# Attention heads issued two at a time, with the per-step order of the PE, ACT and DVE streams rearranged around the pairs

A Trainium2 kernel in raw Bass, reviewed for correctness before it was run.

## The reference

~~~python
import numpy as np
import jax
import jax.numpy as jnp
def _softmax(x, axis=-1):
    return jax.nn.softmax(x, axis=axis)
def _gelu(x):
    return jax.nn.gelu(x, approximate=True)
def _silu(x):
    return jax.nn.silu(x)
def _sigmoid(x):
    return jax.nn.sigmoid(x)
def _layernorm(x, axis=-1, eps=1e-05):
    m = jnp.mean(x, axis=axis, keepdims=True)
    v = jnp.var(x, axis=axis, keepdims=True)
    return (x - m) / jnp.sqrt(v + eps)
def _scatter_add(tgt, idx, src, axis=0):
    return tgt.at[idx].add(src)
def _segment_sum(src, seg, n):
    return jax.ops.segment_sum(src, seg, n)
kernel_name = 'mk_flamingo_gated_d1_seqx_r2_db0393'
def setup_inputs(seed: int=0):
    np.random.seed(seed)
    _w = jnp.asarray
    def _rec_inputs():
        import jax
        import jax.numpy as jnp
        _rk = jax.random.key(seed)
        x = -0.0002928 + 1 * jax.random.normal(jax.random.fold_in(_rk, 1), (16, 256, 512), jnp.float32)
        _lenS = 256 - jax.random.randint(jax.random.fold_in(_rk, 7), (16,), 0, max(1, 256 // 4) + 1, jnp.int32)
        _lenS2 = 256 - jax.random.randint(jax.random.fold_in(_rk, 8), (16,), 0, max(1, 256 // 4) + 1, jnp.int32)
        _ctx_1024P = jax.random.normal(jax.random.fold_in(_rk, 11), (16, 16, 512), jnp.float32)
        _ctx_1024c = jax.random.dirichlet(jax.random.fold_in(_rk, 511), 0.3 * jnp.ones((16,), jnp.float32), (16, 256))
        _ctx_1024t = jnp.einsum('bsk,bkd->bsd', _ctx_1024c, _ctx_1024P)
        _ctx_1024t = _ctx_1024t * jax.lax.rsqrt(jnp.mean(jnp.square(_ctx_1024t)) + 1e-12) * 0.953939
        ctx_1024 = -1.39393e-06 + 0.999914 * (_ctx_1024t + 0.3 * jax.random.normal(jax.random.fold_in(_rk, 611), (16, 256, 512), jnp.float32))
        _g = jax.random.normal(jax.random.fold_in(_rk, 9001), (2, 1), jnp.float32)
        _g = jnp.sign(_g) * jnp.maximum(jnp.abs(_g), 1.0) + (_g == 0) * 1.0
        g_xattn = _g[0]
        g_ffn = _g[1]
        return (x, ctx_1024, g_xattn, g_ffn)
    x, ctx_1024, g_xattn, g_ffn = _rec_inputs()
    def _L0_xattn_setup():
        import jax, jax.numpy as jnp
        import numpy as np
        B, S, D, NH = (2, 1024, 512, 8)
        DH = D // NH
        EPS = 1e-06
        LN_EPS = 1e-05
        def _mlstm_cell(q, k, v, igate_w, igate_b, fgate_w, fgate_b, ln_scale):
            Slen = q.shape[0]
            ifg = jnp.concatenate([q, k, v], axis=-1)
            ig = (ifg @ igate_w.T + igate_b).T
            fg = (ifg @ fgate_w.T + fgate_b).T
            qh = q.reshape(Slen, NH, DH).transpose(1, 0, 2)
            kh = k.reshape(Slen, NH, DH).transpose(1, 0, 2)
            vh = v.reshape(Slen, NH, DH).transpose(1, 0, 2)
            log_f = jax.nn.log_sigmoid(fg)
            cs = jnp.cumsum(log_f, axis=1)
            fg_mat = cs[:, :, None] - cs[:, None, :]
            mask = jnp.tril(jnp.ones((Slen, Slen), dtype=bool))
            log_fg_mat = jnp.where(mask, fg_mat, -jnp.inf)
            log_D = log_fg_mat + ig[:, None, :]
            max_log_D = jnp.max(log_D, axis=-1, keepdims=True)
            D_mat = jnp.exp(log_D - max_log_D)
            qk = jnp.einsum('hsd,htd->hst', qh, kh) / np.sqrt(DH)
            C = qk * D_mat
            normalizer = jnp.maximum(jnp.abs(C.sum(axis=-1, keepdims=True)), jnp.exp(-max_log_D))
            h = jnp.einsum('hst,htd->hsd', C / (normalizer + EPS), vh)
            h = h.transpose(1, 0, 2).reshape(Slen, D)
            mu = h.mean(axis=-1, keepdims=True)
            var = h.var(axis=-1, keepdims=True)
            return (h - mu) / jnp.sqrt(var + LN_EPS) * ln_scale
        key = jax.random.key(seed)
        ks = jax.random.split(key, 8)
        rnd = lambda k, sh, s=1.0: jax.random.normal(k, sh, dtype=jnp.float32) * s
        return {'q': rnd(ks[0], (B, S, D)), 'k': rnd(ks[1], (B, S, D)), 'v': rnd(ks[2], (B, S, D)), 'igate_w': rnd(ks[3], (NH, 3 * D), 0.02), 'igate_b': jnp.linspace(3.0, 6.0, NH, dtype=jnp.float32), 'fgate_w': rnd(ks[4], (NH, 3 * D), 0.02), 'fgate_b': rnd(ks[5], (NH,), 0.3162278), 'ln_scale': jnp.ones((D,), dtype=jnp.float32)}
    _L0_xattn_all = _L0_xattn_setup()
    _L0_xattn_in = {k: v for k, v in _L0_xattn_all.items() if k in ('igate_w', 'igate_b', 'fgate_w', 'fgate_b', 'ln_scale')}
    del _L0_xattn_all
    def _L0_ffn_setup():
        import jax, jax.numpy as jnp
        import numpy as np
        H = 512
        I = 256
        E = 16
        K = 2
        N_SHARED = 2
        IS = I * N_SHARED
        B, S = (2, 1024)
        key = jax.random.key(seed)
        ks = jax.random.split(key, 9)
        sc = 0.02
        return {'hidden_states': jax.random.normal(ks[0], (B, S, H), jnp.float32), 'router_w': jax.random.normal(ks[1], (E, H), jnp.float32) * sc, 'expert_gate': jax.random.normal(ks[2], (E, H, I), jnp.float32) * sc, 'expert_up': jax.random.normal(ks[3], (E, H, I), jnp.float32) * sc, 'expert_down': jax.random.normal(ks[4], (E, I, H), jnp.float32) * sc, 'shared_gate': jax.random.normal(ks[5], (H, IS), jnp.float32) * sc, 'shared_up': jax.random.normal(ks[6], (H, IS), jnp.float32) * sc, 'shared_down': jax.random.normal(ks[7], (IS, H), jnp.float32) * sc}
    _L0_ffn_all = _L0_ffn_setup()
    _L0_ffn_in = {k: v for k, v in _L0_ffn_all.items() if k in ('router_w', 'expert_gate', 'expert_up', 'expert_down', 'shared_gate', 'shared_up', 'shared_down')}
    del _L0_ffn_all
    return {'x': x, 'ctx_1024': ctx_1024, 'g_xattn': g_xattn, 'g_ffn': g_ffn, 'L0_xattn_igate_w': _L0_xattn_in['igate_w'], 'L0_xattn_igate_b': _L0_xattn_in['igate_b'], 'L0_xattn_fgate_w': _L0_xattn_in['fgate_w'], 'L0_xattn_fgate_b': _L0_xattn_in['fgate_b'], 'L0_xattn_ln_scale': _L0_xattn_in['ln_scale'], 'L0_ffn_router_w': _L0_ffn_in['router_w'], 'L0_ffn_expert_gate': _L0_ffn_in['expert_gate'], 'L0_ffn_expert_up': _L0_ffn_in['expert_up'], 'L0_ffn_expert_down': _L0_ffn_in['expert_down'], 'L0_ffn_shared_gate': _L0_ffn_in['shared_gate'], 'L0_ffn_shared_up': _L0_ffn_in['shared_up'], 'L0_ffn_shared_down': _L0_ffn_in['shared_down']}
def reference(x, ctx_1024, g_xattn, g_ffn, L0_xattn_igate_w, L0_xattn_igate_b, L0_xattn_fgate_w, L0_xattn_fgate_b, L0_xattn_ln_scale, L0_ffn_router_w, L0_ffn_expert_gate, L0_ffn_expert_up, L0_ffn_expert_down, L0_ffn_shared_gate, L0_ffn_shared_up, L0_ffn_shared_down):
    import jax
    import jax.numpy as jnp
    def _L0_xattn_ref(q, k, v, igate_w, igate_b, fgate_w, fgate_b, ln_scale):
        import jax, jax.numpy as jnp
        import numpy as np
        B, S, D, NH = (2, 1024, 512, 8)
        DH = D // NH
        EPS = 1e-06
        LN_EPS = 1e-05
        def _mlstm_cell(q, k, v, igate_w, igate_b, fgate_w, fgate_b, ln_scale):
            Slen = q.shape[0]
            ifg = jnp.concatenate([q, k, v], axis=-1)
            ig = (ifg @ igate_w.T + igate_b).T
            fg = (ifg @ fgate_w.T + fgate_b).T
            qh = q.reshape(Slen, NH, DH).transpose(1, 0, 2)
            kh = k.reshape(Slen, NH, DH).transpose(1, 0, 2)
            vh = v.reshape(Slen, NH, DH).transpose(1, 0, 2)
            log_f = jax.nn.log_sigmoid(fg)
            cs = jnp.cumsum(log_f, axis=1)
            fg_mat = cs[:, :, None] - cs[:, None, :]
            mask = jnp.tril(jnp.ones((Slen, Slen), dtype=bool))
            log_fg_mat = jnp.where(mask, fg_mat, -jnp.inf)
            log_D = log_fg_mat + ig[:, None, :]
            max_log_D = jnp.max(log_D, axis=-1, keepdims=True)
            D_mat = jnp.exp(log_D - max_log_D)
            qk = jnp.einsum('hsd,htd->hst', qh, kh) / np.sqrt(DH)
            C = qk * D_mat
            normalizer = jnp.maximum(jnp.abs(C.sum(axis=-1, keepdims=True)), jnp.exp(-max_log_D))
            h = jnp.einsum('hst,htd->hsd', C / (normalizer + EPS), vh)
            h = h.transpose(1, 0, 2).reshape(Slen, D)
            mu = h.mean(axis=-1, keepdims=True)
            var = h.var(axis=-1, keepdims=True)
            return (h - mu) / jnp.sqrt(var + LN_EPS) * ln_scale
        return jax.vmap(lambda qq, kk, vv: _mlstm_cell(qq, kk, vv, igate_w, igate_b, fgate_w, fgate_b, ln_scale))(q, k, v)
    def _L0_ffn_ref(hidden_states, router_w, expert_gate, expert_up, expert_down, shared_gate, shared_up, shared_down):
        import jax, jax.numpy as jnp
        import numpy as np
        H = 512
        I = 256
        E = 16
        K = 2
        N_SHARED = 2
        IS = I * N_SHARED
        B, S = (2, 1024)
        orig_shape = hidden_states.shape
        x = hidden_states.reshape(-1, H)
        T = x.shape[0]
        scores = jax.nn.softmax(x @ router_w.T, axis=-1)
        topk_w, topk_idx = jax.lax.top_k(scores, K)
        topk_w = topk_w / jnp.sum(topk_w, axis=-1, keepdims=True)
        gates = jnp.zeros((T, E), x.dtype).at[jnp.arange(T)[:, None], topk_idx].add(topk_w)
        g = jnp.einsum('th,ehi->tei', x, expert_gate)
        u = jnp.einsum('th,ehi->tei', x, expert_up)
        a = jax.nn.silu(g) * u
        y = jnp.einsum('tei,eih,te->th', a, expert_down, gates)
        s = jax.nn.silu(x @ shared_gate) * (x @ shared_up) @ shared_down
        return (y + s).reshape(orig_shape)
    x = x + jnp.tanh(g_xattn[0]) * _L0_xattn_ref(_layernorm(x, axis=-1), ctx_1024, ctx_1024, L0_xattn_igate_w, L0_xattn_igate_b, L0_xattn_fgate_w, L0_xattn_fgate_b, L0_xattn_ln_scale)
    x = x + jnp.tanh(g_ffn[0]) * _L0_ffn_ref(_layernorm(x, axis=-1), L0_ffn_router_w, L0_ffn_expert_gate, L0_ffn_expert_up, L0_ffn_expert_down, L0_ffn_shared_gate, L0_ffn_shared_up, L0_ffn_shared_down)
    return x
_drawn_inputs = setup_inputs
def setup_inputs(seed=0):
    import zlib
    import numpy as np
    out = dict(_drawn_inputs(seed))
    spreads = {'L0_xattn_ln_scale': (1.0, 0.2)}
    factors = {'L0_ffn_router_w': 3.532,
     'L0_ffn_expert_gate': 3.369,
     'L0_ffn_expert_up': 3.306,
     'L0_ffn_expert_down': 3.306}
    for name, (base, spread) in spreads.items():
        noise = np.random.default_rng([zlib.crc32(name.encode()), seed]).standard_normal(out[name].shape)
        drawn = base * np.exp(spread * noise) if base else spread * noise
        out[name] = jnp.asarray(drawn.astype(out[name].dtype))
    for name, factor in factors.items():
        out[name] = (out[name] * factor).astype(out[name].dtype)
    return out
~~~

## The kernel before

This version passed the check below.

Parts that the change does not touch are left out, as marked.

~~~python
from contextlib import ExitStack
import concourse.bass as bass
from concourse import mybir
F32 = mybir.dt.float32
F32R = mybir.dt.float32r
BF16 = mybir.dt.bfloat16
I32 = mybir.dt.int32
U32 = mybir.dt.uint32
ALU = mybir.AluOpType
ACT = mybir.ActivationFunctionType
AX_X = mybir.AxisListType.X
P = 128
B, S, D = 16, 256, 512
NH, DH = 8, 64
E, I = 16, 256
IS = 512
PARTS = ((0, 0), (0, 1), (1, 0))
FG = 32
TOPK = 2
T = B * S
ST = S // P
NT = T // P
DC = D // P
IC = I // P
SC = IS // P
LN_EPS = 1e-5
NORM_EPS = 1e-6
QK_SCALE = DH ** -0.5
MASK = 1e30
CAP = T + P
DUMP = E * CAP
TILES = (T * TOPK + E * (P - 1)) // P
TILES += TILES % 2
RING = 2
XRING = 4
TRI = S + P
VW = DH + 1
# ... lines 38 to 53 left out
def flamingo_kernel(nc, x, ctx_in, g_xattn, g_ffn, igate_w, igate_b, fgate_w, fgate_b, ln_scale,
# ... lines 55 to 59 left out
    routed_x = nc.dram_tensor("routed_x", (DUMP + P, D), F32).ap()
    routed_y = nc.dram_tensor("routed_y", (TILES * P, D), F32).ap()
    with ExitStack() as stack:
        def sb(name, shape, dt=F32):
            return stack.enter_context(nc.sbuf_tensor(name, shape, dt))
        def event(name, per=1, start=0):
            return Event(stack.enter_context(nc.semaphore(name)), per, start)
        bank = [stack.enter_context(nc.psum_tensor(f"bank{n}", [P, 512], F32)) for n in range(8)]
        TP, SM, MB, QK, HO, FF = bank[0], bank[1], bank[2:4], bank[4:6], bank[6], bank[7]
        GU = [FF, TP, FF, FF]
# ... lines 70 to 87 left out
        EW = DC * 2 * I + IC * D
# ... lines 89 to 290 left out
        N_SMALL = 8
        N_SHARED = 3
# ... lines 293 to 296 left out
        def _(sp):
# ... lines 298 to 309 left out
            sp.wait_ge(shared_in.sem, shared_in.upto(0))
            def load_next(b, more=True):
                sp.wait_ge(ctxT_made.sem, ctxT_made.upto(b.n - 2))
                apart(sp)
# ... lines 314 to 316 left out
                if more:
                    sp.wait_ge(x_in[b.par].sem, x_in[b.par].upto(b.half))
                    apart(sp)
                    load_x(b + 2)
# ... lines 321 to 354 left out
        def _(pool):
# ... lines 356 to 403 left out
            def values(b):
                pool.wait_ge(c_in[b.par].sem, c_in[b.par].upto(b.half))
                pool.wait_ge(pv_made.sem, pv_made.upto(b.n - 2))
                apart(pool)
# ... lines 408 to 451 left out
            def step(t, ahead=True, front=True, attend=True, route=True, rest=True):
                N, F, A, G, H = t + 2, t + 1, t, t + -1, t + -2
# ... lines 454 to 545 left out
        def _(act):
# ... lines 547 to 557 left out
            for to, of in small:
                act.dma_start(to, of).then_inc(small_in.sem, 16)
            for k, of in enumerate((shared_gate, shared_up, shared_down)):
                to = sh_in[:, k * DC * D:(k + 1) * DC * D].rearrange("p (c i) -> p c i", c=DC)
                act.dma_start(to, of.rearrange("(c p) i -> p c i", p=P)).then_inc(weights_in.sem, 16)
# ... lines 563 to 566 left out
            def turn_ctx(b, j):
                act.wait_ge(ctx_turned.sem, ctx_turned.upto(b.n, j + 1))
                act.wait_ge(qk_made.sem, qk_made.upto(b.n - 2))
                turn_out(j, ctxT[:, b.par]).then_inc(ctxT_made.sem, 1)
            def turn_x(b, j):
                act.wait_ge(xn_turned.sem, xn_turned.upto(b.n, j + 1))
                turn_out(j, xnT[:, b.par]).then_inc(xnT_made.sem, 1)
            def turn(b, j):
                act.wait_ge(x2_turned.sem, x2_turned.upto(b.n, j + 1))
                act.wait_ge(sh_made.sem, sh_made.upto(b.n - 1))
                turn_out(j, x2nT[:, 0]).then_inc(x2nT_made.sem, 1)
            def log_gates(b):
                act.wait_ge(f_abs_made.sem, f_abs_made.upto(b.n))
                s.activation(f_row[FG:, :], f_row[FG:, :], ACT.Exp, scale=-1.0).then_inc(f_exp_made.sem, 1)
                act.wait_ge(f_exp_made.sem, f_exp_made.upto(b.n))
                s.activation(f_row[FG:, :], f_row[FG:, :], ACT.Ln, bias=1.0).then_inc(f_ln_made.sem, 1)
            def columns(b):
                act.wait_ge(key_made.sem, key_made.upto(b.n))
                act.wait_ge(heads_made.sem, heads_made.upto(b.n - 2))
                s.activation(norm_floor[:, b.par], max_log[:, :, :], ACT.Exp, scale=-1.0
                             ).then_inc(floor_made.sem, 1)
            def head(b, h):
                act.wait_ge(key_made.sem, key_made.upto(b.n))
                act.wait_ge(max_spread.sem, max_spread.upto(b.n, h + 1))
                act.wait_ge(c_made.sem, c_made.upto(b.n, h - 1))
                k = h % 2
                s.activation(decay[:, k, 0:S], MB[k][:, 0:S], ACT.Exp,
                             bias=key_log[:, b.par, 0, h:h + 1], scale=-1.0)
                s.activation(decay[:, k, S:TRI], MB[k][:, S:TRI], ACT.Exp,
                             bias=key_log[:, b.par, 1, h:h + 1], scale=-1.0).then_inc(decay_made.sem, 1)
            def top(b):
                act.wait_ge(gap_made.sem, gap_made.upto(b.n))
                s.activation(gap_exp[:, :], gap[:, :], ACT.Exp).then_inc(gap_exp_made.sem, 1)
            def shared(b, m):
                act.wait_ge(sh_made.sem, sh_made.upto(b.n, m + 1))
                act.wait_ge(sh_silu_made.sem, sh_silu_made.upto(b.n, m))
                s.activation(silu_t[:, :], GU[m][:, 0:S], ACT.Tanh, scale=0.5).then_inc(sh_tanh_made.sem, 1)
            def keep(b, m):
                act.wait_ge(sh_act_made.sem, sh_act_made.upto(b.n, m + 1))
                act.wait_ge(sh_down_made.sem, sh_down_made.upto(b.n - 1))
                s.copy(sh_actT[:, 0, m, :], sh_act[:, m % 2, :]).then_inc(sh_hi_made.sem, 1)
            def pad_rows():
                act.wait_ge(pads_made.sem, pads_made.upto(0))
                with act.Fori(E // 2, 3 * E // 4) as e:
                    row = act.value_load(pad_tab[0:1, bass.ds(e, 1)], min_val=0, max_val=DUMP - P)
                    act.dma_start(routed_x[bass.ds(row, P), :], zeros[:, :]).then_inc(padded.sem, 16)
            def step(t, front=True, attend=True, route=True, rest=True):
                F, A, G, H = t + 1, t, t + -1, t + -2
                if attend:
                    head(A, 0)
                if rest:
                    keep(H, 1)
                    shared(H, 2)
                if attend:
                    head(A, 1)
                if front:
                    turn_ctx(F, 0)
                if rest:
                    keep(H, 2)
                    shared(H, 3)
                if attend:
                    head(A, 2)
                if front:
                    turn_ctx(F, 1)
                if rest:
                    keep(H, 3)
                if attend:
                    head(A, 3)
                if front:
                    turn_x(F, 0)
                if attend:
                    head(A, 4)
                if front:
                    turn_x(F, 1)
                if rest and route:
                    top(H)
                if attend:
                    head(A, 5)
                if route:
                    turn(G, 0)
                if attend:
                    head(A, 6)
                if route:
                    turn(G, 1)
                if attend:
                    head(A, 7)
                if front:
                    log_gates(F)
                if route:
                    shared(G, 0)
                    keep(G, 0)
                    shared(G, 1)
                if front:
                    columns(F)
            def drain(G, H):
                keep(H, 1)
                shared(H, 2)
                keep(H, 2)
                top(H)
                shared(H, 3)
                keep(H, 3)
                turn(G, 0)
                turn(G, 1)
                top(G)
                shared(G, 0)
                keep(G, 0)
                shared(G, 1)
            step(Item(0, -1), attend=False, route=False, rest=False)
            step(Item(0, 0), route=False, rest=False)
# ... lines 676 to 696 left out
            def copy_y(t):
                act.wait_ge(y_made.sem, y_made.upto(t.n))
                act.wait_ge(y_stored[t.par].sem, y_stored[t.par].upto(t.half - 1))
                s.copy(y_out[:, t.par, :], bank[5 + t.par][:, :]).then_inc(y_copied.sem, 1)
            def store_y(t):
                act.wait_ge(y_copied.sem, y_copied.upto(t.n))
                apart(act)
                act.dma_start(routed_y[bass.ds(t.n * P, P), :], y_out[:, t.par, :]
                              ).then_inc(y_stored[t.par].sem, 16)
            def expert_step(t, before=True, ahead2=True, ahead1=True):
                if ahead2:
                    copy_x(t + 2)
# ... lines 709 to 725 left out
        def _(pe):
            mm, tr = nc.tensor.matmul, nc.tensor.transpose
            pe.wait_ge(pool_const.sem, FIRST_CONSTS)
            pe.wait_ge(small_in.sem, small_in.upto(N_SMALL - 1))
            for c in range(3 * DC):
                tr(SM[:, c * 16:(c + 1) * 16], gate_rows[:, c * P:(c + 1) * P], ident[0:2 * NH, 0:2 * NH])
            for c in range(DC):
                last = tr(SM[:, (3 * DC + c) * 16:(3 * DC + c + 1) * 16],
                          router_rows[:, c * P:(c + 1) * P], ident[0:E, 0:E])
            last.then_inc(wT_made.sem, 1)
            pe.wait_ge(wT_copied.sem, 7)
            def turn_tile(src):
                for c in range(DC):
                    last = tr(TP[:, c * P:(c + 1) * P], src[:, c * P:(c + 1) * P], ident[:, :])
                return last
            def turn(b, j, front):
                pe.wait_ge(x2n_made.sem, x2n_made.upto(b.n, j + 1))
                pe.wait_ge(x2lo_made.sem, x2lo_made.upto(b.n, j))
# ... lines 744 to 748 left out
            def turn_ctx(b, j):
                pe.wait_ge(c_in[b.par].sem, c_in[b.par].upto(b.half))
                pe.wait_ge(ctxT_made.sem, ctxT_made.upto(b.n, j))
                pe.wait_ge(xnT_made.sem, xnT_made.upto(b.n - 1))
# ... lines 753 to 758 left out
                pe.wait_ge(xnT_made.sem, xnT_made.upto(b.n, j))
                turn_tile(xn[:, :]).then_inc(xn_turned.sem, 1)
            def gates_pe(b):
                pe.wait_ge(xnT_made.sem, xnT_made.upto(b.n))
                pe.wait_ge(ctxT_made.sem, ctxT_made.upto(b.n))
                pe.wait_ge(key_made.sem, key_made.upto(b.n - 1))
                for c in range(2 * DC):
                    src = (xnT if c < DC else ctxT)[:, b.par, c % DC, :]
                    last = mm(SM[0:FG + NH, 0:S], gate_wT[:, c, :], src, start=(c == 0), stop=(c == 2 * DC - 1))
                last.then_inc(gates_made.sem, 1)
            def columns(b, route):
                pe.wait_ge(pool_const.sem, POOL_CONSTS)
                pe.wait_ge(row_step.sem, row_step.upto(b.n, 5))
                if route:
                    pe.wait_ge(logits_made.sem, logits_made.upto(b.n - 2))
                else:
                    pe.wait_ge(gates_read.sem, gates_read.upto(b.n))
                apart(pe)
                for j in range(ST):
                    last = tr(row_columns[:, j, :], key_max[:, j * P:(j + 1) * P], ident[0:FG + NH, 0:FG + NH])
                last.then_inc(columns_turned.sem, 1)
            def head(b, h):
                k = h % 2
                rows = slice(DH * (h % 2), DH * (h % 2) + DH)
                c = h // 2
                pe.wait_ge(xnT_made.sem, xnT_made.upto(b.n))
                pe.wait_ge(ctxT_made.sem, ctxT_made.upto(b.n))
                pe.wait_ge(row_step.sem, row_step.upto(b.n))
                pe.wait_ge(c_made.sem, c_made.upto(b.n, h - 1))
                pe.wait_ge(decay_made.sem, decay_made.upto(b.n, h - 1))
                mm(QK[k][:, 0:S], ctxT[rows, b.par, c, 0:P], xnT[rows, b.par, c, 0:S],
                   start=True, stop=True)
                mm(QK[k][:, S:TRI], ctxT[rows, b.par, c, P:S], xnT[rows, b.par, c, P:S],
                   start=True, stop=True).then_inc(qk_made.sem, 1)
                for at, n in ((0, S), (S, P)):
                    mm(MB[k][:, at:at + n], head_sel[0:96, h, :], max_parts[0:96, b.par, S - n:S],
                       start=True, stop=False)
                    last = mm(MB[k][:, at:at + P], identb[:, :], mask_b[:, :], start=False, stop=True)
                last.then_inc(max_spread.sem, 1)
            def pv(b, h):
                k = h % 2
                pe.wait_ge(c_made.sem, c_made.upto(b.n, h + 1))
                pe.wait_ge(v_made.sem, v_made.upto(b.n))
                if h % 2 == 0:
                    pe.wait_ge(heads_made.sem, heads_made.upto(b.n, h // 2))
                r = 2 * k * VW
                mm(HO[:, r:r + VW], cmat[:, k, 0:P], v_aug[:, b.par, 0, h, :], start=True, stop=True)
                mm(HO[:, r + VW:r + 2 * VW], cmat[:, k, P:S], v_aug[:, b.par, 0, h, :],
                   start=True, stop=False)
                mm(HO[:, r + VW:r + 2 * VW], cmat[:, k, S:TRI], v_aug[:, b.par, 1, h, :],
                   start=False, stop=True).then_inc(pv_made.sem, 1)
            def rank(b, front, attend):
                pe.wait_ge(chosen_made.sem, chosen_made.upto(b.n, 2))
                if front:
                    pe.wait_ge(gates_read.sem, gates_read.upto(b.n + 3))
                elif attend:
                    pe.wait_ge(key_made.sem, key_made.upto(b.n + 2))
                mm(SM[:, 0:E], before_b[:, :], chosen[:, 0, :], start=True, stop=False)
                mm(SM[:, 0:E], ones_b[:, :], taken[:, b.par, :], start=False, stop=True)
                mm(SM[:, E:2 * E], before_b[:, :], chosen[:, 1, :], start=True, stop=False)
                mm(SM[:, E:2 * E], ones_b[:, :], taken_mid[:, :], start=False, stop=True
                   ).then_inc(ranks_made.sem, 1)
            def router(b, front):
# ... lines 822 to 825 left out
                for c in range(DC):
                    for p, (w_part, x_part) in enumerate(PARTS):
                        last = mm(SM[:, 0:S], router_wT[:, w_part, c, :], x2nT[:, x_part, c, :],
                                  start=(c + p == 0), stop=(c == DC - 1 and p == 2))
                last.then_inc(router_made.sem, 1)
            def logits_pe(b):
                pe.wait_ge(logit_row_made.sem, logit_row_made.upto(b.n))
                apart(pe)
                for j in range(ST):
                    last = tr(SM[:, j * E:(j + 1) * E], logit_row[:, j * P:(j + 1) * P], ident[0:E, 0:E])
                last.then_inc(logits_turned.sem, 1)
            def shared(b, m):
                pe.wait_ge(shared_in.sem, shared_in.upto(0))
# ... lines 839 to 841 left out
                elif m > 1:
                    pe.wait_ge(sh_act_made.sem, sh_act_made.upto(b.n, 1 if m == 2 else 3))
                for at, w in ((0, sh_gate), (S, sh_up)):
                    for c in range(DC):
                        for p, (w_part, x_part) in enumerate(PARTS):
                            last = mm(GU[m][:, at:at + S], w[:, w_part, c, m * P:(m + 1) * P], x2nT[:, x_part, c, :],
                                      start=(c + p == 0), stop=(c == DC - 1 and p == 2))
                last.then_inc(sh_made.sem, 1)
            def shared_down(b, j):
                pe.wait_ge(sh_act_made.sem, sh_act_made.upto(b.n))
                if j:
                    pe.wait_ge(base_made.sem, base_made.upto(b.n, j))
                for m in range(SC):
                    pe.wait_ge(sh_lo_made.sem, sh_lo_made.upto(b.n, m + 1))
                    for p, (w_part, x_part) in enumerate(PARTS):
                        last = mm(FF[:, :], sh_actT[:, x_part, m, j * P:(j + 1) * P], sh_down[:, w_part, m, :],
                                  start=(m + p == 0), stop=(m == SC - 1 and p == 2))
                last.then_inc(sh_down_made.sem, 1)
            def count_rows(b):
                pe.wait_ge(chosen_made.sem, chosen_made.upto(B - 1))
                pe.wait_ge(place_step.sem, place_step.upto(B - 1, 1))
                mm(SM[:, 0:E], ones_b[:, :], taken[:, B % 2, :], start=True, stop=True).then_inc(counts_made.sem, 1)
            def step(t, front=True, attend=True, route=True, rest=True):
                F, A, G, H = t + 1, t, t + -1, t + -2
                if attend:
                    head(A, 0)
                if rest:
                    shared(H, 2)
                if attend:
                    head(A, 1)
                    pv(A, 0)
                if front:
                    turn_ctx(F, 0)
                if rest:
                    shared(H, 3)
                if attend:
                    head(A, 2)
                    pv(A, 1)
                if front:
                    turn_ctx(F, 1)
                if rest:
                    shared_down(H, 0)
                if attend:
                    head(A, 3)
                if front:
                    turn_x(F, 0)
                if attend:
                    pv(A, 2)
                    head(A, 4)
                if front:
                    turn_x(F, 1)
                if attend:
                    pv(A, 3)
                if rest:
                    shared_down(H, 1)
                if front:
                    gates_pe(F)
                if attend:
                    head(A, 5)
                if route:
                    turn(G, 0, front)
                if attend:
                    pv(A, 4)
                    head(A, 6)
                if route:
                    turn(G, 1, front)
                if rest and route:
                    rank(H, front, attend)
                if attend:
                    pv(A, 5)
                    head(A, 7)
                if route:
                    router(G, front)
                    shared(G, 0)
                    logits_pe(G)
                if attend:
                    pv(A, 6)
                if route:
                    shared(G, 1)
                if front:
                    columns(F, route)
                if attend:
                    pv(A, 7)
            def drain(G, H):
                shared(H, 2)
                shared(H, 3)
                turn(G, 0, False)
                shared_down(H, 0)
                turn(G, 1, False)
                rank(H, False, False)
                router(G, False)
                shared_down(H, 1)
                logits_pe(G)
                rank(G, False, False)
                count_rows(G)
                shared(G, 0)
                shared(G, 1)
            step(Item(0, -1), attend=False, route=False, rest=False)
            step(Item(0, 0), route=False, rest=False)
            step(Item(0, 1), rest=False)
            step(Item(0, 2))
            with pe.Fori(0, (B - 6) // 2) as i:
                step(Item(i, 3))
                step(Item(i, 4))
# ... lines 946 to 953 left out
            def turn_rows(n, t, k):
                pe.wait_ge(xt_in[k].sem, n)
                pe.wait_ge(xt_lo_made.sem, xt_lo_made.upto(t.n - 2))
                for c in range(DC):
                    last = tr(bank[t.par][:, c * P:(c + 1) * P], xt[:, k, c * P:(c + 1) * P], ident[:, :])
                last.then_inc(xt_turned.sem, 1)
            def expert_of(t):
                return pe.value_load(expert_tab[0:1, bass.ds(t.n, 1)], min_val=0, max_val=E - 1)
            def gate_up(t, e, slot):
# ... lines 963 to 965 left out
                for c in range(DC):
                    for p, (w_part, x_part) in enumerate(PARTS):
                        last = mm(bank[2 + t.par][:, :], xtT[:, x_part, t.par, c * P:(c + 1) * P],
                                  w_gu[:, bass.ds(slot, 1), w_part, c, :].rearrange("p a i -> p (a i)"),
                                  start=(c + p == 0), stop=(c == DC - 1 and p == 2))
                last.then_inc(gu_made.sem, 1)
            def turn_act(t):
                pe.wait_ge(act_made.sem, act_made.upto(t.n))
                pe.wait_ge(actT_made.sem, actT_made.upto(t.n - 1))
                for c in range(IC):
                    last = tr(bank[4][:, c * P:(c + 1) * P], act_a[:, t.par, c * P:(c + 1) * P], ident[:, :])
                last.then_inc(act_turned.sem, 1)
            def down(t):
                slot = pe.snap(expert_of(t) % RING)
                pe.wait_ge(actT_made.sem, actT_made.upto(t.n))
                pe.wait_ge(y_copied.sem, y_copied.upto(t.n - 2))
                for c in range(IC):
                    for p, (w_part, x_part) in enumerate(PARTS):
                        last = mm(bank[5 + t.par][:, :], act_aT[:, x_part, t.par, c * P:(c + 1) * P],
                                  w_dn[:, bass.ds(slot, 1), w_part, c, :].rearrange("p a i -> p (a i)"),
                                  start=(c + p == 0), stop=(c == IC - 1 and p == 2))
                last.then_inc(y_made.sem, 1)
            def expert_step(t, k, lap, ahead2=True, ahead1=True):
                if ahead1:
                    e = expert_of(t + 1)
# ... lines 991 to 1011 left out
        def _(dve):
# ... lines 1013 to 1035 left out
            def stats(b):
                dve.wait_ge(x_in[b.par].sem, x_in[b.par].upto(b.half))
                apart(dve)
                for j in range(ST):
# ... lines 1040 to 1045 left out
                v.tensor_scalar(ln_var[:, b.par], ln_mv[:, b.par, :, 1], LN_EPS, None, ALU.add
                                ).then_inc(ln_var_made.sem, 1)
            def norm_front(b, j):
                dve.wait_ge(ln_rstd_made.sem, ln_rstd_made.upto(b.n))
                dve.wait_ge(xn_turned.sem, xn_turned.upto(b.n, j))
                v.tensor_scalar(xn[:, :], base_tile(b, j), ln_mv[:, b.par, j, 0:1], ln_rstd[:, b.par, j:j + 1],
                                ALU.subtract, ALU.mult).then_inc(xn_made.sem, 1)
            def read_gates(b):
                dve.wait_ge(gates_made.sem, gates_made.upto(b.n))
                for k in range(2):
                    rows = slice(k * FG, k * FG + NH)
                    v.tensor_scalar(gates[rows, :], SM[rows, 0:S], gate_bias[rows, :], None, ALU.add
                                    ).then_inc(gates_read.sem, 1)
                dve.wait_ge(gates_read.sem, gates_read.upto(b.n))
                v.scalar_tensor_tensor(f_row[FG:, :], gates[FG:, :], -1.0, gates[FG:, :], ALU.mult, ALU.max
                                       ).then_inc(f_abs_made.sem, 1)
            def rows(b):
                dve.wait_ge(pool_const.sem, POOL_CONSTS)
                dve.wait_ge(f_ln_made.sem, f_ln_made.upto(b.n))
# ... lines 1065 to 1076 left out
                v.tensor_tensor(key_max[FG:, :], max_row[:, :], cum_row[:, :], ALU.add
                                ).then_inc(row_step.sem, 1)
                dve.wait_ge(max_spread.sem, max_spread.upto(b.n - 2))
                v.tensor_copy(max_parts[0:NH, b.par, :], max_row[:, :]).then_inc(row_step.sem, 1)
                dve.wait_ge(row_step.sem, row_step.upto(b.n, 6))
                v.tensor_tensor(max_rest[:, :], max_row[:, :], max_parts[0:NH, b.par, :], ALU.subtract
# ... lines 1083 to 1085 left out
                dve.wait_ge(row_step.sem, row_step.upto(b.n, 8))
                v.tensor_copy(max_parts[32:32 + NH, b.par, :], max_mid[:, :]).then_inc(row_step.sem, 1)
                v.tensor_tensor(max_parts[64:64 + NH, b.par, :], max_rest[:, :], max_mid[:, :],
                                ALU.subtract).then_inc(row_step.sem, 1)
            def columns(b):
                dve.wait_ge(columns_turned.sem, columns_turned.upto(b.n))
                dve.wait_ge(decay_made.sem, decay_made.upto(b.n - 2))
                v.tensor_copy(key_log[:, b.par], row_columns[:, :, 0:NH]).then_inc(key_made.sem, 1)
                v.tensor_copy(max_log[:, :, :], row_columns[:, :, FG:]).then_inc(key_made.sem, 1)
            def head(b, h):
                k = h % 2
                dve.wait_ge(qk_made.sem, qk_made.upto(b.n, h + 1))
                dve.wait_ge(decay_made.sem, decay_made.upto(b.n, h + 1))
                dve.wait_ge(pv_made.sem, pv_made.upto(b.n, h - 1))
                v.scalar_tensor_tensor(cmat[:, k, :], QK[k][:, 0:TRI], QK_SCALE, decay[:, k, :],
                                       ALU.mult, ALU.mult).then_inc(c_made.sem, 1)
            def out_pair(b, q):
                dve.wait_ge(pv_made.sem, pv_made.upto(b.n, 2 * q + 2))
                dve.wait_ge(floor_made.sem, floor_made.upto(b.n))
# ... lines 1105 to 1132 left out
            def center(b):
                for j in range(ST):
                    v.scalar_tensor_tensor(heads[:, j, :], heads[:, j, :], h_mv[:, j, 0:1], ln_row[:, :],
                                           ALU.subtract, ALU.mult).then_inc(post_step.sem, 1)
            def x2_add(b):
                dve.wait_ge(post_step.sem, post_step.upto(b.n, 3 * ST))
                dve.wait_ge(h_rstd_made.sem, h_rstd_made.upto(b.n))
# ... lines 1140 to 1155 left out
            def post_norm(b):
                dve.wait_ge(x2_rstd_made.sem, x2_rstd_made.upto(b.n))
                dve.wait_ge(scattered[b.par].sem, scattered[b.par].upto(b.half - 1))
                for j in range(ST):
                    v.tensor_scalar(x2n[:, b.par, j, :], base_tile(b, j), x2_mv[:, j, 0:1],
# ... lines 1161 to 1168 left out
            def top(b):
# ... lines 1170 to 1206 left out
                v.tensor_copy(all_hot[:, bass.ds(b.n, 1)].rearrange("p a n e -> p (a n e)"),
                              one_hot[:, :, :, :].rearrange("p j k e -> p (j k e)")
                              ).then_inc(route_kept.sem, 1)
            def rank(b):
                dve.wait_ge(ranks_made.sem, ranks_made.upto(b.n))
                v.tensor_tensor(place[:, :, :], SM[:, 0:ST * E].rearrange("p (j n) -> p j n", j=ST),
# ... lines 1213 to 1220 left out
                dve.wait_ge(place_step.sem, place_step.upto(b.n, 3))
                dve.wait_ge(scattered[b.par].sem, scattered[b.par].upto(b.half - 1))
                v.tensor_copy(slot_u[:, b.par, :], slot_f[:, :]).then_inc(slots_made.sem, 1)
                v.tensor_copy(all_slot[:, bass.ds(b.n, 1), :].rearrange("p a n -> p (a n)"), slot_f[:, :]
                              ).then_inc(route_kept.sem, 1)
            def shared(b, m):
# ... lines 1227 to 1231 left out
                v.scalar_tensor_tensor(sh_act[:, m % 2, :], sh_act[:, m % 2, :], 0.5, GU[m][:, S:2 * S],
                                       ALU.mult, ALU.mult).then_inc(sh_act_made.sem, 1)
            def turn(b, j):
                dve.wait_ge(x2nT_made.sem, x2nT_made.upto(b.n, j + 1))
                own = x2nT[:, :, :, j * P:(j + 1) * P]
                v.tensor_tensor(own[:, 1], TP[:, :].rearrange("p (c t) -> p c t", c=DC), own[:, 0], ALU.subtract
                                ).then_inc(x2lo_made.sem, 1)
            def shared_down(b, j):
                dve.wait_ge(sh_down_made.sem, sh_down_made.upto(b.n, j + 1))
                v.scalar_tensor_tensor(base_tile(b, j), FF[:, :], tanh_g[:, 1:2], base_tile(b, j),
                                       ALU.mult, ALU.add
                                       ).then_inc(base_made.sem, 1)
            steps = [0]
            def then(ins):
                steps[0] += 1
                ins.then_inc(table_step.sem, 1)
                dve.wait_ge(table_step.sem, steps[0])
            def count_rows(b):
                then(v.memset(zeros, 0.0))
                dve.wait_ge(counts_made.sem, counts_made.upto(0))
                then(v.tensor_copy(count[:, :], SM[:, 0:E]))
                then(v.tensor_tensor(pad_f[:, :], count[:, :], expert_row[:, :], ALU.add))
                v.tensor_copy(pad_tab[:, :], pad_f[0:1, :]).then_inc(pads_made.sem, 1)
            def step(t, ahead=True, front=True, attend=True, route=True, rest=True):
                N, F, A, G, H = t + 2, t + 1, t, t + -1, t + -2
                if attend:
                    head(A, 0)
                if route:
                    h_stats(G)
                if rest:
                    shared(H, 2)
                if attend:
                    head(A, 1)
                if route:
                    center(G)
                if ahead:
                    stats(N)
                if rest:
                    shared(H, 3)
                if attend:
                    head(A, 2)
                if front:
                    norm_front(F, 0)
                if route:
                    x2_add(G)
                if attend:
                    out_pair(A, 0)
                if rest:
                    shared_down(H, 0)
                if attend:
                    head(A, 3)
                if front:
                    norm_front(F, 1)
                if route:
                    x2_stats(G)
                if attend:
                    head(A, 4)
                    out_pair(A, 1)
                if route:
                    post_norm(G)
                if rest and route:
                    top(H)
                if rest:
                    shared_down(H, 1)
                if attend:
                    head(A, 5)
                if route:
                    turn(G, 0)
                if front:
                    read_gates(F)
                if attend:
                    head(A, 6)
                if route:
                    turn(G, 1)
                if rest and route:
                    rank(H)
                if attend:
                    head(A, 7)
                    out_pair(A, 2)
                if route:
                    router(G)
                if front:
                    rows(F)
                if route:
                    shared(G, 0)
                    keep_logits(G)
                    shared(G, 1)
                if front:
                    columns(F)
                if attend:
                    out_pair(A, 3)
            def drain(G, H):
                h_stats(G)
                shared(H, 2)
                center(G)
                x2_add(G)
                x2_stats(G)
                top(H)
                shared(H, 3)
                post_norm(G)
                turn(G, 0)
                shared_down(H, 0)
                turn(G, 1)
                rank(H)
                router(G)
                shared_down(H, 1)
                keep_logits(G)
                top(G)
                rank(G)
                count_rows(G)
                shared(G, 0)
                shared(G, 1)
# ... lines 1344 to 1396 left out
            def rest_x(t):
                dve.wait_ge(xtT_made.sem, xtT_made.upto(t.n))
                v.tensor_tensor(xtT[:, 1, t.par, :], bank[t.par][:, :], xtT[:, 0, t.par, :], ALU.subtract
                                ).then_inc(xt_lo_made.sem, 1)
            def expert_step(t, ahead2=True, ahead1=True):
                copy_actT(t)
                if ahead2:
# ... lines 1404 to 1427 left out
            weights = all_w[:, :, :].rearrange("p b n -> p (b n)")
            def combine(lap, k, more=True):
                n = lap * 4 + k
                dve.wait_ge(y_got[k].sem, y_got[k].upto(lap))
# ... lines 1432 to 1450 left out
FIRST_CONSTS = 5
POOL_CONSTS = 23
TABLE_STEPS = 17
_INS = ['x', 'ctx_1024', 'g_xattn', 'g_ffn', 'L0_xattn_igate_w', 'L0_xattn_igate_b', 'L0_xattn_fgate_w',
        'L0_xattn_fgate_b', 'L0_xattn_ln_scale', 'L0_ffn_router_w', 'L0_ffn_expert_gate', 'L0_ffn_expert_up',
        'L0_ffn_expert_down', 'L0_ffn_shared_gate', 'L0_ffn_shared_up', 'L0_ffn_shared_down']
_OUTS = [((B, S, D), 'float32')]
def kernel(**inputs):
# ... lines 1459 to 1464 left out
    for name in _INS:
        a = _np.ascontiguousarray(inputs[name])
        arrays[f"in_{name}_dram"] = a
        args.append(nc.dram_tensor(f"in_{name}_dram", a.shape, _mybir.dt.from_np(a.dtype), kind="ExternalInput").ap())
    for i, (shape, dtype) in enumerate(_OUTS):
        dt = _mybir.dt.from_np(_np.dtype(dtype))
        args.append(nc.dram_tensor(f"out_{i}_dram", shape, dt, kind="ExternalOutput").ap())
# ... lines 1472 to 1476 left out
~~~

## The change

The two heads of a pair occupy partitions 0–63 and 64–127 of `ctxT` and `xnT`, so their QK matmuls use different row groups of the PE array and can overlap when issued alternately. `head` on PE becomes `pair(b, q)`, which issues the QK products of both heads interleaved and then both mask/max spreads. The ACT, PE and DVE step functions are re-laid so that heads go in twos, and other items' work fills the gaps between one pair's scores, its PV products and its normalisation. The arithmetic, the buffers and the semaphores stay the same.

~~~diff
--- before.py
+++ after.py
@@ -613,46 +613,41 @@
             def step(t, front=True, attend=True, route=True, rest=True):
                 F, A, G, H = t + 1, t, t + -1, t + -2
                 if attend:
                     head(A, 0)
+                    head(A, 1)
                 if rest:
                     keep(H, 1)
                     shared(H, 2)
-                if attend:
-                    head(A, 1)
                 if front:
                     turn_ctx(F, 0)
+                if attend:
+                    head(A, 2)
+                    head(A, 3)
                 if rest:
                     keep(H, 2)
                     shared(H, 3)
-                if attend:
-                    head(A, 2)
                 if front:
                     turn_ctx(F, 1)
                 if rest:
                     keep(H, 3)
                 if attend:
-                    head(A, 3)
+                    head(A, 4)
+                    head(A, 5)
                 if front:
                     turn_x(F, 0)
-                if attend:
-                    head(A, 4)
-                if front:
                     turn_x(F, 1)
                 if rest and route:
                     top(H)
                 if attend:
-                    head(A, 5)
+                    head(A, 6)
+                    head(A, 7)
                 if route:
                     turn(G, 0)
-                if attend:
-                    head(A, 6)
+                if front:
+                    log_gates(F)
                 if route:
                     turn(G, 1)
-                if attend:
-                    head(A, 7)
-                if front:
-                    log_gates(F)
                 if route:
                     shared(G, 0)
                     keep(G, 0)
                     shared(G, 1)
@@ -776,26 +771,27 @@
                 apart(pe)
                 for j in range(ST):
                     last = tr(row_columns[:, j, :], key_max[:, j * P:(j + 1) * P], ident[0:FG + NH, 0:FG + NH])
                 last.then_inc(columns_turned.sem, 1)
-            def head(b, h):
-                k = h % 2
-                rows = slice(DH * (h % 2), DH * (h % 2) + DH)
-                c = h // 2
+            def pair(b, q):
                 pe.wait_ge(xnT_made.sem, xnT_made.upto(b.n))
                 pe.wait_ge(ctxT_made.sem, ctxT_made.upto(b.n))
                 pe.wait_ge(row_step.sem, row_step.upto(b.n))
-                pe.wait_ge(c_made.sem, c_made.upto(b.n, h - 1))
-                pe.wait_ge(decay_made.sem, decay_made.upto(b.n, h - 1))
-                mm(QK[k][:, 0:S], ctxT[rows, b.par, c, 0:P], xnT[rows, b.par, c, 0:S],
-                   start=True, stop=True)
-                mm(QK[k][:, S:TRI], ctxT[rows, b.par, c, P:S], xnT[rows, b.par, c, P:S],
-                   start=True, stop=True).then_inc(qk_made.sem, 1)
-                for at, n in ((0, S), (S, P)):
-                    mm(MB[k][:, at:at + n], head_sel[0:96, h, :], max_parts[0:96, b.par, S - n:S],
-                       start=True, stop=False)
-                    last = mm(MB[k][:, at:at + P], identb[:, :], mask_b[:, :], start=False, stop=True)
-                last.then_inc(max_spread.sem, 1)
+                pe.wait_ge(c_made.sem, c_made.upto(b.n, 2 * q))
+                pe.wait_ge(decay_made.sem, decay_made.upto(b.n, 2 * q))
+                for at, frm, n in ((0, 0, S), (S, P, P)):
+                    for k in range(2):
+                        half = slice(DH * k, DH * (k + 1))
+                        last = mm(QK[k][:, at:at + n], ctxT[half, b.par, q, frm:frm + P], xnT[half, b.par, q, S - n:S],
+                                  start=True, stop=True)
+                        if at:
+                            last.then_inc(qk_made.sem, 1)
+                for k in range(2):
+                    for at, n in ((0, S), (S, P)):
+                        mm(MB[k][:, at:at + n], head_sel[0:96, 2 * q + k, :], max_parts[0:96, b.par, S - n:S],
+                           start=True, stop=False)
+                        last = mm(MB[k][:, at:at + P], identb[:, :], mask_b[:, :], start=False, stop=True)
+                    last.then_inc(max_spread.sem, 1)
             def pv(b, h):
                 k = h % 2
                 pe.wait_ge(c_made.sem, c_made.upto(b.n, h + 1))
                 pe.wait_ge(v_made.sem, v_made.upto(b.n))
@@ -863,66 +859,57 @@
                 mm(SM[:, 0:E], ones_b[:, :], taken[:, B % 2, :], start=True, stop=True).then_inc(counts_made.sem, 1)
             def step(t, front=True, attend=True, route=True, rest=True):
                 F, A, G, H = t + 1, t, t + -1, t + -2
                 if attend:
-                    head(A, 0)
+                    pair(A, 0)
                 if rest:
                     shared(H, 2)
                 if attend:
-                    head(A, 1)
                     pv(A, 0)
+                    pv(A, 1)
                 if front:
                     turn_ctx(F, 0)
+                if attend:
+                    pair(A, 1)
                 if rest:
                     shared(H, 3)
                 if attend:
-                    head(A, 2)
-                    pv(A, 1)
+                    pv(A, 2)
+                    pv(A, 3)
                 if front:
                     turn_ctx(F, 1)
+                if attend:
+                    pair(A, 2)
                 if rest:
                     shared_down(H, 0)
-                if attend:
-                    head(A, 3)
                 if front:
                     turn_x(F, 0)
                 if attend:
-                    pv(A, 2)
-                    head(A, 4)
+                    pv(A, 4)
+                    pv(A, 5)
                 if front:
                     turn_x(F, 1)
                 if attend:
-                    pv(A, 3)
+                    pair(A, 3)
                 if rest:
                     shared_down(H, 1)
                 if front:
                     gates_pe(F)
                 if attend:
-                    head(A, 5)
+                    pv(A, 6)
+                    pv(A, 7)
                 if route:
                     turn(G, 0, front)
-                if attend:
-                    pv(A, 4)
-                    head(A, 6)
-                if route:
-                    turn(G, 1, front)
                 if rest and route:
                     rank(H, front, attend)
-                if attend:
-                    pv(A, 5)
-                    head(A, 7)
-                if route:
+                if route:
+                    turn(G, 1, front)
                     router(G, front)
                     shared(G, 0)
                     logits_pe(G)
-                if attend:
-                    pv(A, 6)
-                if route:
                     shared(G, 1)
                 if front:
                     columns(F, route)
-                if attend:
-                    pv(A, 7)
             def drain(G, H):
                 shared(H, 2)
                 shared(H, 3)
                 turn(G, 0, False)
@@ -1255,61 +1242,60 @@
             def step(t, ahead=True, front=True, attend=True, route=True, rest=True):
                 N, F, A, G, H = t + 2, t + 1, t, t + -1, t + -2
                 if attend:
                     head(A, 0)
+                    head(A, 1)
                 if route:
                     h_stats(G)
                 if rest:
                     shared(H, 2)
-                if attend:
-                    head(A, 1)
                 if route:
                     center(G)
+                if attend:
+                    out_pair(A, 0)
+                if route:
+                    x2_add(G)
+                if attend:
+                    head(A, 2)
+                    head(A, 3)
                 if ahead:
                     stats(N)
                 if rest:
                     shared(H, 3)
-                if attend:
-                    head(A, 2)
+                if route:
+                    x2_stats(G)
+                if attend:
+                    out_pair(A, 1)
                 if front:
                     norm_front(F, 0)
-                if route:
-                    x2_add(G)
-                if attend:
-                    out_pair(A, 0)
+                if attend:
+                    head(A, 4)
+                    head(A, 5)
+                if route:
+                    post_norm(G)
                 if rest:
                     shared_down(H, 0)
-                if attend:
-                    head(A, 3)
                 if front:
                     norm_front(F, 1)
-                if route:
-                    x2_stats(G)
-                if attend:
-                    head(A, 4)
-                    out_pair(A, 1)
-                if route:
-                    post_norm(G)
+                if attend:
+                    out_pair(A, 2)
                 if rest and route:
                     top(H)
+                if attend:
+                    head(A, 6)
+                    head(A, 7)
                 if rest:
                     shared_down(H, 1)
-                if attend:
-                    head(A, 5)
+                if front:
+                    read_gates(F)
                 if route:
                     turn(G, 0)
-                if front:
-                    read_gates(F)
-                if attend:
-                    head(A, 6)
-                if route:
-                    turn(G, 1)
                 if rest and route:
                     rank(H)
                 if attend:
-                    head(A, 7)
-                    out_pair(A, 2)
-                if route:
+                    out_pair(A, 3)
+                if route:
+                    turn(G, 1)
                     router(G)
                 if front:
                     rows(F)
                 if route:
@@ -1317,10 +1303,8 @@
                     keep_logits(G)
                     shared(G, 1)
                 if front:
                     columns(F)
-                if attend:
-                    out_pair(A, 3)
             def drain(G, H):
                 h_stats(G)
                 shared(H, 2)
                 center(G)
~~~

## The check

The check is the build for the chip, then a run in the instruction-level simulator with its race detector on. The run must end, and the outputs must be finite and agree with the reference within bounds. The ways it can end:

A. it passes
B. a data race: two accesses to the same memory (SBUF, PSUM or DRAM) that nothing orders, a PSUM bank conflict among them
C. a semaphore race: a wait that different increments can meet, or an increment or clear that is not ordered with a wait and can change what the wait sees
D. deadlock or hang: instructions wait on each other for ever, whether the build finds the cycle, the simulator stops, or the run times out
E. NaN or inf turns up in an output or on the way
F. wrong values: finite, but they differ from the reference by more than the check allows
G. a read of memory that was never written or still holds another tile's data, or an access out of bounds
H. the build refuses the kernel: no space, an operand or instruction that the hardware rules do not allow, or a check of the builder such as low-precision accumulation
I. the chip stops the program with an error

## The review, before the run

**`pair` itself.** The slices match the old ones. `at=0` gives `ctxT[..., 0:P]` by `xnT[..., 0:S]`, and `at=S` gives `P:S` by `P:S`. Each QK bank uses 384 of its 512 columns. `qk_made` and `max_spread` each rise twice per pair, so 8 per item, as before.

The waits `c_made.upto(b.n, 2 * q)` and `decay_made.upto(b.n, 2 * q)` cover the readers of both QK banks and both MB banks. The interleaved matmuls target different banks with closed groups. The Trainium skill's TensorE page says matmuls complete in program order, so the increment on the second block covers the first. Safe.

**HO, `cmat`, `decay`.** `pv` of an even head waits `heads_made.upto(b.n, h // 2)`, and `out_pair` waits for both `pv` of its pair. `cmat` is guarded by `pv_made.upto(b.n, h - 1)` and `decay` by `c_made.upto(b.n, h - 1)`. Safe.

**TP, FF, SM banks.** The order on TP is still turn_ctx 0/1, turn_x 0/1, turn 0/1, shared(G,1). FF still runs shared 2, 3, down 0, 1, then shared(G,0). On SM, `rank(H)` now precedes `turn(G, 1)`, but it still follows `gates_pe(F)` under `gates_read.upto(b.n + 3)` and still precedes `router`. Safe.

**Cycles among PE, ACT and DVE.**
- `turn_x(F,0)` on PE needs `norm_front(F,0)`, which DVE runs before head 4.
- `norm_front(F,1)` needs that turn, and PE does not wait for head 6 before it.
- `log_gates(F)` needs `read_gates(F)`, which needs `gates_pe(F)`, issued before `pv(A,6)`.
- `rank(H)` on PE needs `top(H)`, and ACT's part of that follows `turn_x(F,1)`.

No cycle appears in the shown code. The Pool order is hidden. If Pool serves `stats(N)` before the `h_rstd` of G, then moving `stats(N)` behind `x2_add(G)` would block. The old DVE order ran `h_stats(G)` first, so that is unlikely.

**`heads` on DVE: the place of least trust.** `center` works in place on `heads[:, j, :]`. That index has no `b.par`, so there is one copy for all items. `h_stats(G)`, `center(G)` and `x2_add(G)` consume item G = t−1. `out_pair(A, q)` appears to fill two heads' columns for item t and signals `heads_made`.

The old order was `center(G)`, then `x2_add(G)`, then `out_pair(A, 0)`, so the old item was consumed before the first overwrite. The new order is `center(G)`, `out_pair(A, 0)`, `x2_add(G)`. Pair 0 would write columns 0–127 of both row tiles with item t's unnormalised heads. `x2_add` would then read all 512 columns as item t−1.

The waits do not help. `x2_add` waits `post_step.upto(b.n, 3 * ST)`, which `center` reached before `out_pair`, and `h_rstd_made.upto(b.n)`, which depends on `h_stats`. Neither names `heads_made` of item A, so nothing orders `out_pair`'s write with `x2_add`'s read.

Both instructions run on DVE. The skill's VectorE page says back-to-back DVE instructions do not make a read-after-write safe without a semaphore. The kernel follows that rule elsewhere, for example by waiting on `gates_read` before it reads `gates`. The detector should therefore report the pair.

It first happens in `step(Item(0, 1), rest=False)`, where A = 1 and G = 0. That is long before any output can be compared. If same-engine order were accepted, a quarter of the attention output would come from the wrong item, and the result would be wrong but finite. The bodies of `out_pair` and `x2_add` are hidden. A second buffer would clear this, but the unparitied index in `center` argues against a second buffer.

**Other overwrites.** `out_pair(A,1..3)` all come after `x2_add(G)`. `stats(N)` writes the parity whose reader ran in the previous step. Numerics, dtypes and space are unchanged.

Chances: A 12%, B 58%, C 1%, D 8%, E 1%, F 17%, G 1%, H 1%, I 1%.

Forecast: B.

## The result

The version failed with a data race.

~~~text
RaceCondition: Single-core race (core 0)
READ(area0) without proper synchronization with prior op WRITE(area0) which is DVE instruction #99, but this READ is only synchronized with DVE instructions through #98.
Prior Instruction I-6273 : DVE TensorTensor wait:S[norm_step]>=20 out=[dt.float32@area0_set+2048:[[3072, 128], [64, 2], [512, 2], [1, 64]]] in=[dt.float32@bank6_set:[[512, 128], [65, 4], [1, 64]], dt.float32@norm_inv_set:[[4, 128], [1, 4], [0, 64]]] op=AluOpType.mult  update:S[heads_made]++1
Current Instruction I-6276 : DVE TensorScalarPtr wait:S[h_rstd_made]>=1 out=[dt.float32@base_out_set:[[16384, 128], [1, 512]]] in=[dt.float32@area0_set+2048:[[3072, 128], [1, 512]], dt.float32@h_rstd_set:[[2, 128], [1, 1]], dt.float32@base_out_set:[[16384, 128], [1, 512]]] op0=AluOpType.mult reverse0=False op1=AluOpType.add reverse1=False apply_transpose=False is_tensor_scalar_addr=False is_scalar_tensor_tensor=True is_tensor_tensor_scan=False negate_second_output=False  update:S[x2_made]++1
~~~

## The repair

A later version passed the same check. Against the failing version:

~~~diff
--- before.py
+++ after.py
@@ -1244,22 +1244,21 @@
                 if attend:
                     head(A, 0)
                     head(A, 1)
                 if route:
                     h_stats(G)
                 if rest:
                     shared(H, 2)
                 if route:
                     center(G)
+                    x2_add(G)
                 if attend:
                     out_pair(A, 0)
-                if route:
-                    x2_add(G)
                 if attend:
                     head(A, 2)
                     head(A, 3)
                 if ahead:
                     stats(N)
                 if rest:
                     shared(H, 3)
                 if route:
                     x2_stats(G)
~~~

## Why

**The lines.** The change put these calls in the DVE `step` in this order:

`center(G)`, then `out_pair(A, 0)`, then `x2_add(G)`.

All three use `heads`. `center` works in place on `heads[:, j, :]`, an index with no `b.par`, so item G = t−1 and item A = t share one buffer. In the version before, `x2_add(G)` stood ahead of `out_pair(A, 0)`, and item G was consumed before item A began to overwrite it.

**Reading the message.** The prior write is a TensorTensor that multiplies `bank6_set` by `norm_inv_set` and raises `heads_made`. `HO` is `bank[6]`, so this is the write of `out_pair`.

Its output starts at `area0_set+2048`, with 2 blocks at step 64, 2 at step 512 and 64 elements in a row. That is columns 0–127 of both row tiles, which is pair 0.

The current read takes 512 contiguous elements from the same `area0_set+2048`, scales by `h_rstd_set`, adds `base_out_set` and raises `x2_made`. This is `x2_add` on the first row tile. The overlap is columns 0–127.

**Which step.** The read waits `h_rstd_made` >= 1. The write waits `norm_step` >= 20. If each pair raises `norm_step` four times, item 0's four pairs give 16 and the next pair gives 20. That is item 1, pair 0, and so `step(Item(0, 1), rest=False)` with A = 1 and G = 0. The four per pair is inferred, because that part of `out_pair` is left out.

**Why nothing orders them.** The printed waits of `x2_add` are `post_step.upto(b.n, 3 * ST)` and `h_rstd_made.upto(b.n)`. Both concern item G's own statistics and centring. Neither is raised by item A's `out_pair`. The detector therefore finds the read ordered only through DVE #98, while the write is #99.

**The deeper fault.** The order itself is wrong. A wait on `heads_made` before `x2_add` would probably quiet this report (not run). But `x2_add` would then surely read item A's pair 0, not yet centred, in a quarter of its 512 columns and scale it by item G's `h_rstd`. This would happen in every step that has both `attend` and `route`.

**The repair.** It moves `x2_add(G)` to directly after `center(G)`, before `out_pair(A, 0)`. The printed repair contains only this move, so it decides the cause. Item G is now fully read before item A's first write, so it cures the fault and does not merely silence the checker. The pairing on PE and ACT is untouched by the repair and was not at fault.

**Not settled.** What orders `x2_add`'s read with the later `out_pair` write is not printed in full; the passing run shows that it suffices for the check. The simulator stopped at the race, so the size of the numerical error was never seen. Whether the early `x2_add` costs time waiting for `h_rstd_made` is not shown.

## On a chip

Yes: the code issues item A's overwrite of columns 0–127 before item G's read, so in those columns a chip would mostly add the wrong item's heads into `base_out`. The Trainium skill's VectorE page adds that, with no semaphore between two consecutive VectorE instructions, the reader can see part of the written data stale, so the result could mix both items. No chip run is shown.

## The review in hindsight

The review was right in letter, place and mechanism. The deciding step was noticing that `heads[:, j, :]` in `center` has no `b.par`, and then comparing the old and new DVE order: "The new order is `center(G)`, `out_pair(A, 0)`, `x2_add(G)`." It checked the waits of `x2_add` against the new neighbour and found that neither names `heads_made`. It also named the first step where this occurs, which agrees with `h_rstd_made` >= 1 in the message.

Its guess at the hidden body of `out_pair`, columns 0–127 of both row tiles, matches the printed access pattern. It gave wrong values as the outcome if same-engine order were accepted, and so saw that the order itself was wrong as well as the missing wait. No real flaw shows in the part that decided the result.

## What to carry to other kernels

When calls of different pipeline items are reordered within one engine's stream, list every buffer that lacks a parity index. For each one, check that the last reader of the older item still stands before the first writer of the newer item. Waits written for the old order may name only the events that mattered then, so read each moved call's waits against its new neighbours. If the order itself has been reversed, restore it: a wait for the overwrite could satisfy the checker and still deliver the wrong item's data.
